# Spreading the next batch's layernorm and Q/K/V projections over the attention loop, with streamed rope tables and per-block residual loads

A Trainium2 kernel in Tile, reviewed for correctness before it was run.

## The reference

~~~python
import numpy as np
import jax
import jax.numpy as jnp
def _softmax(x, axis=-1):
    return jax.nn.softmax(x, axis=axis)
def _gelu(x):
    return jax.nn.gelu(x, approximate=True)
def _silu(x):
    return jax.nn.silu(x)
def _sigmoid(x):
    return jax.nn.sigmoid(x)
def _layernorm(x, axis=-1, eps=1e-05):
    m = jnp.mean(x, axis=axis, keepdims=True)
    v = jnp.var(x, axis=axis, keepdims=True)
    return (x - m) / jnp.sqrt(v + eps)
def _scatter_add(tgt, idx, src, axis=0):
    return tgt.at[idx].add(src)
def _segment_sum(src, seg, n):
    return jax.ops.segment_sum(src, seg, n)
kernel_name = 'mk_seq_preln_d1_jaxref_r4_64e654'
def setup_inputs(seed: int=0):
    np.random.seed(seed)
    _w = jnp.asarray
    def _L0_attn_setup():
        import jax, jax.numpy as jnp
        import numpy as np
        GAMMA = 0.9
        SCALE_BASE = 512.0
        def _xpos(x, downscale=False):
            B, L, D = x.shape
            half = D // 2
            scale_vec = (jnp.arange(0, D, 2, dtype=jnp.float32) + 0.4 * D) / (1.4 * D)
            power = jnp.arange(L, dtype=jnp.float32) / SCALE_BASE
            scale = scale_vec[None, :] ** power[:, None]
            if downscale:
                scale = 1.0 / scale
            inv_freq = 1.0 / 10000.0 ** (jnp.arange(half, dtype=jnp.float32) / half)
            sinusoid = jnp.arange(L, dtype=jnp.float32)[:, None] * inv_freq[None, :]
            sin = jnp.repeat(jnp.sin(sinusoid) * scale, 2, axis=-1)
            cos = jnp.repeat(jnp.cos(sinusoid) * scale, 2, axis=-1)
            x_even = x[..., 0::2]
            x_odd = x[..., 1::2]
            rot = jnp.stack((-x_odd, x_even), axis=-1).reshape(x.shape)
            return x * cos + rot * sin
        def _get_D(seq_len):
            n = jnp.arange(seq_len, dtype=jnp.float32)[:, None]
            m = jnp.arange(seq_len, dtype=jnp.float32)[None, :]
            D = GAMMA ** jnp.abs(n - m)
            return D
        key = jax.random.key(seed)
        k1, k2, k3, k4 = jax.random.split(key, 4)
        B, L, H, Dh = (8, 512, 256, 256)
        X = jax.random.normal(k1, (B, L, H), dtype=jnp.float32)
        W_Q = jax.random.normal(k2, (H, Dh), dtype=jnp.float32) / H
        W_K = jax.random.normal(k3, (H, Dh), dtype=jnp.float32) / H
        W_V = jax.random.normal(k4, (H, Dh), dtype=jnp.float32) / H
        return {'X': X, 'W_Q': W_Q, 'W_K': W_K, 'W_V': W_V}
    _L0_attn_in = _L0_attn_setup()
    def _L0_ffn_setup():
        import jax, jax.numpy as jnp
        import numpy as np
        BLOCK = 16
        _GRID = jnp.array([0.0, 0.5, 1.0, 1.5, 2.0, 3.0, 4.0, 6.0], dtype=jnp.float32)
        _MID = jnp.array([0.25, 0.75, 1.25, 1.75, 2.5, 3.5, 5.0], dtype=jnp.float32)
        def fp4_quant_dequant(x):
            shape = x.shape
            xb = x.reshape(shape[:-1] + (shape[-1] // BLOCK, BLOCK))
            scale = jnp.max(jnp.abs(xb), axis=-1, keepdims=True) / 6.0
            scale = jnp.maximum(scale, jnp.float32(1e-12))
            xn = xb / scale
            idx = jnp.searchsorted(_MID, jnp.abs(xn))
            q = _GRID[idx] * jnp.sign(xn) * scale
            return q.reshape(shape)
        def fp4_linear(x, w):
            xq = fp4_quant_dequant(x)
            wq = fp4_quant_dequant(w)
            return jnp.einsum('bsk,nk->bsn', xq, wq)
        key = jax.random.key(seed)
        k1, k2, k3, k4 = jax.random.split(key, 4)
        H, I = (256, 704)
        x = jax.random.normal(k1, (4, 1024, H), dtype=jnp.float32)
        w_gate = jax.random.normal(k2, (I, H), dtype=jnp.float32) * 0.02
        w_up = jax.random.normal(k3, (I, H), dtype=jnp.float32) * 0.02
        w_down = jax.random.normal(k4, (H, I), dtype=jnp.float32) * 0.02
        return {'x': x, 'w_gate': w_gate, 'w_up': w_up, 'w_down': w_down}
    _L0_ffn_in = _L0_ffn_setup()
    _d = {'L0_attn_X': _L0_attn_in['X'], 'L0_attn_W_Q': _L0_attn_in['W_Q'], 'L0_attn_W_K': _L0_attn_in['W_K'], 'L0_attn_W_V': _L0_attn_in['W_V'], 'L0_ffn_w_gate': _L0_ffn_in['w_gate'], 'L0_ffn_w_up': _L0_ffn_in['w_up'], 'L0_ffn_w_down': _L0_ffn_in['w_down']}
    _x0 = _d['L0_attn_X']
    _d['L0_attn_X'] = jax.random.normal(jax.random.fold_in(jax.random.key(seed), 1), (8, 2048, 256), dtype=_x0.dtype)
    del _x0
    return _d
def reference(L0_attn_X, L0_attn_W_Q, L0_attn_W_K, L0_attn_W_V, L0_ffn_w_gate, L0_ffn_w_up, L0_ffn_w_down):
    def _L0_attn_ref(X, W_Q, W_K, W_V):
        import jax, jax.numpy as jnp
        import numpy as np
        GAMMA = 0.9
        SCALE_BASE = 512.0
        def _xpos(x, downscale=False):
            B, L, D = x.shape
            half = D // 2
            scale_vec = (jnp.arange(0, D, 2, dtype=jnp.float32) + 0.4 * D) / (1.4 * D)
            power = jnp.arange(L, dtype=jnp.float32) / SCALE_BASE
            scale = scale_vec[None, :] ** power[:, None]
            if downscale:
                scale = 1.0 / scale
            inv_freq = 1.0 / 10000.0 ** (jnp.arange(half, dtype=jnp.float32) / half)
            sinusoid = jnp.arange(L, dtype=jnp.float32)[:, None] * inv_freq[None, :]
            sin = jnp.repeat(jnp.sin(sinusoid) * scale, 2, axis=-1)
            cos = jnp.repeat(jnp.cos(sinusoid) * scale, 2, axis=-1)
            x_even = x[..., 0::2]
            x_odd = x[..., 1::2]
            rot = jnp.stack((-x_odd, x_even), axis=-1).reshape(x.shape)
            return x * cos + rot * sin
        def _get_D(seq_len):
            n = jnp.arange(seq_len, dtype=jnp.float32)[:, None]
            m = jnp.arange(seq_len, dtype=jnp.float32)[None, :]
            D = GAMMA ** jnp.abs(n - m)
            return D
        B, L, H = X.shape
        D = _get_D(L)
        Q = _xpos(X @ W_Q)
        K = _xpos(X @ W_K, downscale=True)
        V = X @ W_V
        scores = jnp.einsum('bqd,bkd->bqk', Q, K)
        p_attn = jax.nn.softmax(scores, axis=-1)
        p_attn = p_attn * D[None, :, :]
        return jnp.einsum('bqk,bkv->bqv', p_attn, V)
    def _L0_ffn_ref(x, w_gate, w_up, w_down):
        import jax, jax.numpy as jnp
        import numpy as np
        BLOCK = 16
        _GRID = jnp.array([0.0, 0.5, 1.0, 1.5, 2.0, 3.0, 4.0, 6.0], dtype=jnp.float32)
        _MID = jnp.array([0.25, 0.75, 1.25, 1.75, 2.5, 3.5, 5.0], dtype=jnp.float32)
        def fp4_quant_dequant(x):
            shape = x.shape
            xb = x.reshape(shape[:-1] + (shape[-1] // BLOCK, BLOCK))
            scale = jnp.max(jnp.abs(xb), axis=-1, keepdims=True) / 6.0
            scale = jnp.maximum(scale, jnp.float32(1e-12))
            xn = xb / scale
            idx = jnp.searchsorted(_MID, jnp.abs(xn))
            q = _GRID[idx] * jnp.sign(xn) * scale
            return q.reshape(shape)
        def fp4_linear(x, w):
            xq = fp4_quant_dequant(x)
            wq = fp4_quant_dequant(w)
            return jnp.einsum('bsk,nk->bsn', xq, wq)
        gate = fp4_linear(x, w_gate)
        y = fp4_linear(x, w_up)
        h = jax.nn.silu(gate) * y
        return fp4_linear(h, w_down)
    x = L0_attn_X
    x = x + _L0_attn_ref(_layernorm(x, axis=-1), L0_attn_W_Q, L0_attn_W_K, L0_attn_W_V)
    x = x + _L0_ffn_ref(_layernorm(x, axis=-1), L0_ffn_w_gate, L0_ffn_w_up, L0_ffn_w_down)
    return x
_drawn_inputs = setup_inputs
def setup_inputs(seed=0):
    import zlib
    import numpy as np
    out = dict(_drawn_inputs(seed))
    spreads = {}
    factors = {'L0_attn_W_Q': 25.63, 'L0_attn_W_K': 25.721, 'L0_attn_W_V': 24.952}
    for name, (base, spread) in spreads.items():
        noise = np.random.default_rng([zlib.crc32(name.encode()), seed]).standard_normal(out[name].shape)
        drawn = base * np.exp(spread * noise) if base else spread * noise
        out[name] = jnp.asarray(drawn.astype(out[name].dtype))
    for name, factor in factors.items():
        out[name] = (out[name] * factor).astype(out[name].dtype)
    return out
~~~

## The kernel before

This version passed the check below.

~~~python
from contextlib import ExitStack
import concourse.bass as bass
import concourse.tile as tile
from concourse import mybir
from concourse._compat import with_exitstack
from concourse.bass import ts
from concourse.masks import make_identity
F32 = mybir.dt.float32
BF16 = mybir.dt.bfloat16
AF = mybir.ActivationFunctionType
ALU = mybir.AluOpType
AX = mybir.AxisListType
P = 128
GROUP = 512
BPG = GROUP // P
BAND = 8
QBLK = 16
AHEAD = 2
EPS = 1e-5
SIXTH = 1.0 / 6.0
@with_exitstack
def preln_xpos_retention_fp4_ffn_kernel(
    ctx: ExitStack,
    tc: tile.TileContext,
    x: bass.AP,
    w_q: bass.AP,
    w_k: bass.AP,
    w_v: bass.AP,
    w_gate: bass.AP,
    w_up: bass.AP,
    w_down: bass.AP,
    rope: bass.AP,
    decay: bass.AP,
    out: bass.AP,
):
    nc = tc.nc
    B, L, H = x.shape
    F = w_gate.shape[0]
    HC = H // P
    NB = L // P
    NG = L // GROUP
    FH = F // 2
    FC = -(-F // P)
    WR = 88
    WC = F // WR
    cpool = ctx.enter_context(tc.tile_pool(name="consts", bufs=1))
    act_p = ctx.enter_context(tc.tile_pool(name="acts", bufs=4))
    prob_p = ctx.enter_context(tc.tile_pool(name="probs", bufs=2))
    ffn_p = ctx.enter_context(tc.tile_pool(name="ffn", bufs=2))
    small = ctx.enter_context(tc.tile_pool(name="small", bufs=4))
    ps_s = ctx.enter_context(tc.tile_pool(name="ps_s", bufs=2, space=bass.MemoryType.PSUM))
    ps_t = ctx.enter_context(tc.tile_pool(name="ps_t", bufs=2, space=bass.MemoryType.PSUM))
    ps_m = ctx.enter_context(tc.tile_pool(name="ps_m", bufs=2, space=bass.MemoryType.PSUM))
    x_tiles = {}
    def load_x(b, g):
        if b >= B:
            return
        t = act_p.tile([P, BPG, H], F32, tag="x", bufs=5, name=f"x_{b}_{g}")
        nc.sync.dma_start(
            t, x[b, g * GROUP : (g + 1) * GROUP, :].rearrange("(c p) d -> p c d", p=P)
        )
        x_tiles[b, g] = t
    load_x(0, 0)
    ident = cpool.tile([P, P], F32, name="ident")
    make_identity(nc, ident)
    neg_half = cpool.tile([P, BPG], F32, name="neg_half")
    nc.gpsimd.memset(neg_half, -0.5)
    w_pair = {}
    for name, src in (("q", w_q), ("k", w_k)):
        raw = prob_p.tile([P, L], F32, tag="p", name=f"w{name}_raw")[:, : HC * H]
        raw = raw.rearrange("p (c d) -> p c d", c=HC)
        nc.sync.dma_start(raw, src.rearrange("(c p) d -> p c d", p=P))
        t = cpool.tile([P, HC, 2, H // 2], F32, name=f"w{name}_pair")
        for half in range(2):
            nc.vector.tensor_copy(t[:, :, half, :], raw[:, :, half::2])
        w_pair[name] = t
    wv_sb = cpool.tile([P, HC, H], F32, name="wv_sb")
    nc.sync.dma_start(wv_sb, w_v.rearrange("(c p) d -> p c d", p=P))
    rope_sb = cpool.tile([P, 4, L], F32, name="rope_sb")
    for g in range(NG):
        nc.sync.dma_start(
            rope_sb[:, :, ts(g, GROUP)],
            rope[:, :, g * GROUP : (g + 1) * GROUP].rearrange("t p l -> p t l"),
        )
        if g + 1 < NG:
            load_x(0, g + 1)
    decay_sb = cpool.tile([P, 2 * BAND + 1, P], F32, name="decay_sb")
    nc.sync.dma_start(decay_sb, decay)
    wg_t = cpool.tile([P, HC, F], F32, name="wg_t")
    wu_t = cpool.tile([P, HC, F], F32, name="wu_t")
    wd_t = cpool.tile([P, FC, H], F32, name="wd_t")
    def layernorm_scale(mv, n, name):
        r = small.tile([P, BPG], F32, tag="rstd", name=f"rstd_{name}")
        nc.vector.tensor_scalar(r[:, :n], mv[:, :n, 1], EPS, None, ALU.add)
        nc.gpsimd.tensor_tensor(r[:, :n], r[:, :n], neg_half[:, :n], ALU.pow)
        return r
    def fp4_normalize(t, rows, n, name):
        nb = n // QBLK
        v = t[:rows, :n]
        v3 = v.rearrange("p (k e) -> p k e", e=QBLK)
        amax = small.tile([P, F // QBLK], F32, tag="amax", bufs=2, name=f"amax_{name}")[:rows, :nb]
        y = small.tile([P, F // QBLK], F32, tag="sixth", bufs=2, name=f"sixth_{name}")[:rows, :nb]
        res = small.tile([P, F // QBLK], F32, tag="res", bufs=2, name=f"res_{name}")[:rows, :nb]
        scale = small.tile([P, F // QBLK], F32, tag="scale", name=f"scale_{name}")[:rows, :nb]
        inv = small.tile([P, F // QBLK], F32, tag="inv", bufs=2, name=f"inv_{name}")[:rows, :nb]
        nc.vector.tensor_reduce(amax, v3, AX.X, ALU.max, apply_absolute_value=True)
        nc.vector.tensor_scalar(y, amax, SIXTH, None, ALU.mult)
        nc.vector.scalar_tensor_tensor(res, y, -4.0, amax, ALU.mult, ALU.add)
        nc.vector.scalar_tensor_tensor(res, y, -2.0, res, ALU.mult, ALU.add)
        nc.vector.scalar_tensor_tensor(scale, res, SIXTH, y, ALU.mult, ALU.add)
        nc.vector.tensor_scalar(scale, scale, 1e-12, None, ALU.max)
        nc.vector.reciprocal(inv, scale)
        nc.gpsimd.tensor_tensor(
            v3, v3, inv.unsqueeze(2).broadcast_to([rows, nb, QBLK]), ALU.mult
        )
        mag = ffn_p.tile([P, F], F32, tag="mag", name=f"mag_{name}")[:rows, :n]
        sgn = ffn_p.tile([P, F], BF16, tag="sgn", name=f"sgn_{name}")[:rows, :n]
        nc.scalar.activation(mag, v, AF.Abs)
        nc.scalar.activation(sgn, v, AF.Sign)
        return v3, mag, sgn, scale, name
    def fp4_round(v3, mag, sgn, scale, name):
        rows, nb, _ = v3.shape
        n = nb * QBLK
        lo = ffn_p.tile([P, F], BF16, tag="lo", bufs=1, name=f"lo_{name}")[:rows, :n]
        hi = ffn_p.tile([P, F], BF16, tag="hi", name=f"hi_{name}")[:rows, :n]
        nc.vector.tensor_scalar(hi, mag, 5.0, 2.0, ALU.is_gt, ALU.mult)
        for mid in (3.5, 2.5):
            nc.vector.scalar_tensor_tensor(hi, mag, mid, hi, ALU.is_gt, ALU.add)
        nc.vector.tensor_scalar(lo, mag, 1.75, None, ALU.is_gt)
        for mid in (1.25, 0.75, 0.25):
            nc.vector.scalar_tensor_tensor(lo, mag, mid, lo, ALU.is_gt, ALU.add)
        nc.vector.scalar_tensor_tensor(hi, lo, 0.5, hi, ALU.mult, ALU.add)
        nc.gpsimd.tensor_tensor(hi, hi, sgn, ALU.mult)
        nc.gpsimd.tensor_tensor(
            v3,
            hi.rearrange("p (k e) -> p k e", e=QBLK),
            scale.unsqueeze(2).broadcast_to([rows, nb, QBLK]),
            ALU.mult,
        )
    def ffn_weights():
        for name, src, dst in (("g", w_gate, wg_t), ("u", w_up, wu_t)):
            raw = prob_p.tile([P, L], F32, tag="p", name=f"w{name}_rows")
            nc.sync.dma_start(
                raw[:WR, : WC * H].rearrange("p (c k) -> p c k", c=WC),
                src.rearrange("(c p) k -> p c k", p=WR),
            )
            for c2 in range(WC // 2):
                fp4_round(*fp4_normalize(raw[:, c2 * 2 * H : (c2 + 1) * 2 * H], WR, 2 * H, f"w{name}{c2}"))
                pt = ps_t.tile([P, 512], F32, tag="t", name=f"pt_w{name}{c2}")
                for kc in range(HC):
                    for j in range(2):
                        nc.tensor.transpose(
                            pt[:, (kc * 2 + j) * WR : (kc * 2 + j + 1) * WR],
                            raw[:WR, (c2 * 2 + j) * H + kc * P : (c2 * 2 + j) * H + (kc + 1) * P],
                            ident[:WR, :WR],
                        )
                nc.scalar.copy(
                    dst[:, :, c2 * 2 * WR : (c2 + 1) * 2 * WR],
                    pt[:, : HC * 2 * WR].rearrange("p (k r) -> p k r", k=HC),
                )
        raw = prob_p.tile([P, L], F32, tag="p", name="wd_rows")
        nc.sync.dma_start(
            raw[:, : HC * F].rearrange("p (c k) -> p c k", c=HC),
            w_down.rearrange("(c p) k -> p c k", p=P),
        )
        for c in range(HC):
            fp4_round(*fp4_normalize(raw[:, c * F : (c + 1) * F], P, F, f"wd{c}"))
        for fc in range(FC):
            w = min(P, F - fc * P)
            pt = ps_t.tile([P, 512], F32, tag="t", name=f"pt_wd{fc}")
            for c in range(HC):
                nc.tensor.transpose(
                    pt[:w, ts(c, P)], raw[:, c * F + fc * P : c * F + fc * P + w], ident
                )
            nc.scalar.copy(wd_t[:w, fc, :], pt[:w, :H])
    qt, kt, vt = {}, {}, {}
    def project(b, g):
        xt = x_tiles[b, g]
        mv = small.tile([P, BPG, 2], F32, tag="mv4", bufs=2, name=f"mv_{b}_{g}")
        for c in range(BPG):
            st = small.tile([P, 6], F32, tag="st", name=f"st_{b}_{g}_{c}")
            nc.vector.bn_stats(st, xt[:, c, :])
            nc.vector.bn_aggr(mv[:, c, :], st)
        rstd = layernorm_scale(mv, BPG, f"a{b}_{g}")
        xn_t = act_p.tile([P, HC, GROUP], F32, tag="xn_t", bufs=2, name=f"xnt_{b}_{g}")
        for c2 in range(BPG // 2):
            pt = ps_t.tile([P, HC, 2, P], F32, tag="t", name=f"pt_x_{b}_{g}_{c2}")
            for j in range(2):
                c = c2 * 2 + j
                xn = ffn_p.tile([P, H], F32, tag="xn", bufs=1, name=f"xn_{b}_{g}_{c}")
                nc.vector.tensor_scalar(
                    xn, xt[:, c, :], mv[:, c, 0:1], rstd[:, c : c + 1], ALU.subtract, ALU.mult
                )
                for hc in range(HC):
                    nc.tensor.transpose(pt[:, hc, j, :], xn[:, ts(hc, P)], ident)
            nc.scalar.copy(
                xn_t[:, :, c2 * 2 * P : (c2 + 1) * 2 * P], pt.rearrange("p h j t -> p h (j t)")
            )
        for name, dst, row in (("q", qt, 0), ("k", kt, 2)):
            cos = rope_sb[:, row, ts(g, GROUP)]
            sin = rope_sb[:, row + 1, ts(g, GROUP)]
            pp = ps_s.tile([P, 2, GROUP], F32, tag="s", name=f"pp_{name}_{b}_{g}")
            for half in range(2):
                for hc in range(HC):
                    nc.tensor.matmul(
                        pp[:, half, :],
                        w_pair[name][:, hc, half, :],
                        xn_t[:, hc, :],
                        start=(hc == 0),
                        stop=(hc == HC - 1),
                    )
            t = act_p.tile([P, 2, GROUP], F32, tag=f"{name}t", name=f"{name}t_{b}_{g}")
            for half, (op, other) in enumerate(((ALU.subtract, 1), (ALU.add, 0))):
                rot = act_p.tile([P, GROUP], F32, tag="rot", bufs=2, name=f"rot_{name}{half}_{b}_{g}")
                nc.vector.tensor_tensor(t[:, half, :], pp[:, half, :], cos, ALU.mult)
                nc.vector.tensor_tensor(rot, pp[:, other, :], sin, ALU.mult)
                nc.gpsimd.tensor_tensor(t[:, half, :], t[:, half, :], rot, op)
            dst[b, g] = t
        v = act_p.tile([P, BPG, H], F32, tag="vt", name=f"v_{b}_{g}")
        for c2 in range(BPG // 2):
            pv = ps_m.tile([P, 2, H], F32, tag="m", name=f"pv_{b}_{g}_{c2}")
            for j in range(2):
                for hc in range(HC):
                    nc.tensor.matmul(
                        pv[:, j, :],
                        xn_t[:, hc, ts(c2 * 2 + j, P)],
                        wv_sb[:, hc, :],
                        start=(hc == 0),
                        stop=(hc == HC - 1),
                    )
            nc.scalar.copy(v[:, c2 * 2 : (c2 + 1) * 2, :], pv)
        vt[b, g] = v
    raw_scores, prob = {}, {}
    def scores(n):
        b, i = divmod(n, NB)
        q = qt[b, i // BPG]
        pss = []
        m2 = small.tile([P, 2], F32, tag="m2", name=f"m2_{n}")
        for half in range(2):
            ps = ps_s.tile([P, 2, GROUP], F32, tag="s", name=f"s_{n}_{half}")
            for dc in range(2):
                for j in range(2):
                    nc.tensor.matmul(
                        ps[:, j, :],
                        q[:, dc, ts(i % BPG, P)],
                        kt[b, half * 2 + j][:, dc, :],
                        start=(dc == 0),
                        stop=(dc == 1),
                    )
            nc.vector.tensor_reduce(m2[:, half : half + 1], ps, AX.XY, ALU.max)
            pss.append(ps)
        nmax = small.tile([P, 1], F32, tag="nmax", name=f"nmax_{n}")
        nc.vector.tensor_reduce(nmax, m2, AX.X, ALU.max, negate=True)
        raw_scores[n] = (pss, nmax)
    def exponentials(n):
        pss, nmax = raw_scores.pop(n)
        pr = prob_p.tile([P, L], F32, tag="p", name=f"p_{n}")
        sums = small.tile([P, 2], F32, tag="sums", name=f"sums_{n}")
        for half in range(2):
            nc.scalar.activation(
                pr[:, half * 2 * GROUP : (half + 1) * 2 * GROUP],
                pss[half].rearrange("p j k -> p (j k)"),
                AF.Exp,
                bias=nmax,
                accum_out=sums[:, half : half + 1],
            )
        prob[n] = (pr, sums)
    mid = {}
    turned = {}
    def chunks_of(n):
        i = n % NB
        lo, hi = max(0, i - BAND), min(NB - 1, i + BAND)
        return [range(j, min(j + BPG, hi + 1)) for j in range(lo, hi + 1, BPG)]
    def turn_p(n, c):
        chunks, pr = chunks_of(n), prob[n][0]
        if c >= len(chunks):
            return
        pt = ps_t.tile([P, BPG, P], F32, tag="t", name=f"pt_p_{n}_{c}")
        for j, k in enumerate(chunks[c]):
            nc.tensor.transpose(pt[:, j, :], pr[:, ts(k, P)], ident)
        p_t = prob_p.tile([P, BPG, P], F32, tag="p_t", bufs=4, name=f"p_t_{n}_{c}")
        d0, w = chunks[c][0] - n % NB + BAND, len(chunks[c])
        nc.vector.tensor_tensor(
            p_t[:, :w, :], pt[:, :w, :], decay_sb[:, d0 : d0 + w, :], ALU.mult
        )
        turned[n, c] = p_t
    def attend(n):
        b, i = divmod(n, NB)
        chunks = chunks_of(n)
        po = ps_m.tile([P, H], F32, tag="m", name=f"o_{n}")
        for c, keys in enumerate(chunks):
            turn_p(n, c + AHEAD)
            p_t = turned.pop((n, c))
            for j, k in enumerate(keys):
                nc.tensor.matmul(
                    po,
                    p_t[:, j, :],
                    vt[b, k // BPG][:, k % BPG, :],
                    start=(k == chunks[0][0]),
                    stop=(k == chunks[-1][-1]),
                )
        _, sums = prob.pop(n)
        rs = small.tile([P, 1], F32, tag="rs", name=f"rs_{n}")
        nc.vector.tensor_tensor(rs, sums[:, 0:1], sums[:, 1:2], ALU.add)
        nc.vector.reciprocal(rs, rs)
        x1 = ffn_p.tile([P, H], F32, tag="x1", bufs=4, name=f"x1_{n}")
        nc.vector.scalar_tensor_tensor(
            x1, po, rs, x_tiles[b, i // BPG][:, i % BPG, :], ALU.mult, ALU.add
        )
        st = small.tile([P, 6], F32, tag="st", name=f"st2_{n}")
        mv = small.tile([P, 1, 2], F32, tag="mv1", bufs=2, name=f"mv2_{n}")
        nc.vector.bn_stats(st, x1)
        nc.vector.bn_aggr(mv[:, 0, :], st)
        rstd = layernorm_scale(mv, 1, f"f{n}")
        xq = ffn_p.tile([P, H], F32, tag="xq", name=f"xq_{n}")
        nc.vector.tensor_scalar(xq, x1, mv[:, 0, 0:1], rstd[:, 0:1], ALU.subtract, ALU.mult)
        mid[n] = (x1, xq)
        return fp4_normalize(xq, P, H, f"x{n}")
    hid = {}
    def turn_xq(n):
        x1, xq = mid.pop(n)
        pt = ps_t.tile([P, HC, P], F32, tag="t", name=f"pt_xq_{n}")
        for hc in range(HC):
            nc.tensor.transpose(pt[:, hc, :], xq[:, ts(hc, P)], ident)
        xq_t = ffn_p.tile([P, HC, P], F32, tag="xq_t", bufs=1, name=f"xq_t_{n}")
        nc.scalar.copy(xq_t, pt)
        mid[n] = (x1, xq_t)
    def gate_up(n):
        x1, xq_t = mid.pop(n)
        pss = []
        for what, w in (("gate", wg_t), ("up", wu_t)):
            ps = ps_s.tile([P, 2, GROUP], F32, tag="s", name=f"{what}_{n}")
            for hc in range(HC):
                for half in range(2):
                    nc.tensor.matmul(
                        ps[:, half, :FH],
                        xq_t[:, hc, :],
                        w[:, hc, ts(half, FH)],
                        start=(hc == 0),
                        stop=(hc == HC - 1),
                    )
            pss.append(ps[:, :, :FH])
        sl = ffn_p.tile([P, 2, FH], F32, tag="silu", bufs=1, name=f"silu_{n}")
        nc.scalar.activation(sl, pss[0], AF.Silu)
        h = ffn_p.tile([P, F], F32, tag="h", name=f"h_{n}")
        nc.vector.tensor_tensor(h.rearrange("p (j f) -> p j f", j=2), pss[1], sl, ALU.mult)
        hid[n] = (x1, h)
        return fp4_normalize(h, P, F, f"h{n}")
    def turn_h(n):
        x1, h = hid.pop(n)
        h_t = ffn_p.tile([P, FC, P], F32, tag="h_t", bufs=1, name=f"h_t_{n}")
        for f0 in range(0, FC, 4):
            nf = min(4, FC - f0)
            pt = ps_t.tile([P, 4, P], F32, tag="t", name=f"pt_h_{n}_{f0}")
            full = 0
            for j in range(nf):
                w = min(P, F - (f0 + j) * P)
                full += w == P
                nc.tensor.transpose(
                    pt[:w, j, :], h[:, (f0 + j) * P : (f0 + j) * P + w], ident
                )
            nc.scalar.copy(h_t[:, f0 : f0 + full, :], pt[:, :full, :])
            if full < nf:
                w = F - (FC - 1) * P
                nc.scalar.copy(h_t[:w, FC - 1, :], pt[:w, nf - 1, :])
        hid[n] = (x1, h_t)
    def down(n):
        b, i = divmod(n, NB)
        x1, h_t = hid.pop(n)
        pd = ps_m.tile([P, H], F32, tag="m", name=f"d_{n}")
        for fc in range(FC):
            w = min(P, F - fc * P)
            nc.tensor.matmul(
                pd, h_t[:w, fc, :], wd_t[:w, fc, :], start=(fc == 0), stop=(fc == FC - 1)
            )
        o = ffn_p.tile([P, H], F32, tag="o", name=f"out_{n}")
        nc.vector.tensor_tensor(o, pd, x1, ALU.add)
        nc.sync.dma_start(out[b, ts(i, P), :], o)
    total = B * NB
    def feed_forward(n, more, halves):
        if 0 <= n - 3 < total:
            turn_h(n - 3)
        if 0 <= n - 2 < total:
            halves.append(gate_up(n - 2))
        more(1)
        for half in halves:
            fp4_round(*half)
        more(2)
        if 0 <= n - 3 < total:
            down(n - 3)
        more(3)
    for n in range(total + 3):
        b, i = divmod(n, NB)
        if n < total and i == 0:
            if n:
                for c in range(AHEAD):
                    turn_p(n - 1, c)
                turn_xq(n - 2)
            halves = [attend(n - 1)] if n else []
            project(b, 0)
            feed_forward(n, lambda g: project(b, g), halves)
            load_x(b + 1, 0)
            scores(n)
            exponentials(n)
            if n == 0:
                ffn_weights()
            continue
        if n - 1 < total:
            for c in range(AHEAD):
                turn_p(n - 1, c)
        if n < total:
            scores(n)
        if 0 <= n - 2 < total:
            turn_xq(n - 2)
        if n < total:
            exponentials(n)
        halves = []
        if n - 1 < total:
            halves.append(attend(n - 1))
            bp, ip = divmod(n - 1, NB)
            if ip % BPG == BPG - 1 and ip // BPG + 1 < NG:
                load_x(bp + 1, ip // BPG + 1)
        feed_forward(n, lambda g: None, halves)
def _rope_tables(np, L, D):
    f4 = np.float32
    half = D // 2
    at = np.arange(L, dtype=f4)
    base = ((np.arange(0, D, 2, dtype=f4) + f4(0.4 * D)) / f4(1.4 * D)).astype(np.float64)
    power = (at / f4(512.0)).astype(np.float64)
    scale = (base[:, None] ** power[None, :]).astype(f4)
    expo = (np.arange(half, dtype=f4) / f4(half)).astype(np.float64)
    inv_freq = f4(1.0) / (10000.0**expo).astype(f4)
    angle = (inv_freq[:, None] * at[None, :]).astype(np.float64)
    cos, sin = np.cos(angle).astype(f4), np.sin(angle).astype(f4)
    inverse = f4(1.0) / scale
    return np.ascontiguousarray(np.stack([cos * scale, sin * scale, cos * inverse, sin * inverse]))
def _decay_blocks(np):
    at = np.arange(P)
    away = np.arange(-BAND, BAND + 1) * P
    d = np.abs(away[None, :, None] + at[:, None, None] - at[None, None, :])
    return (np.float64(np.float32(0.9)) ** d).astype(np.float32)
_INS = [
    "L0_attn_X", "L0_attn_W_Q", "L0_attn_W_K", "L0_attn_W_V",
    "L0_ffn_w_gate", "L0_ffn_w_up", "L0_ffn_w_down",
]
def kernel(**inputs):
    import numpy as _np
    import concourse.bacc as _bacc
    from concourse.bass_utils import run_bass_kernel_spmd as _run
    nc = _bacc.Bacc("TRN2", target_bir_lowering=False, num_devices=1)
    given = {name: _np.ascontiguousarray(inputs[name]) for name in _INS}
    shape = given["L0_attn_X"].shape
    given["rope"] = _rope_tables(_np, shape[1], shape[2])
    given["decay"] = _decay_blocks(_np)
    arrays, args = {}, []
    for name, a in given.items():
        arrays[f"in_{name}_dram"] = a
        args.append(
            nc.dram_tensor(f"in_{name}_dram", a.shape, mybir.dt.from_np(a.dtype), kind="ExternalInput").ap()
        )
    args.append(nc.dram_tensor("out_0_dram", shape, F32, kind="ExternalOutput").ap())
    with tile.TileContext(nc) as tc:
        preln_xpos_retention_fp4_ffn_kernel(tc, *args)
    r = _run(nc, [arrays], core_ids=[0])
    return r.results[0]["out_0_dram"]
~~~

## The change

The change removes the projection burst at each batch boundary. Batch 0 is projected up front. After that, every block iteration runs one of four parts (normalize, V, K, Q) for a 512-token group four groups ahead, so projection work overlaps the current batch's attention and feed-forward. The resident rope table becomes a double-buffered per-group load and the residual rows are reloaded per block. The SBUF this frees pays for deeper K, Q and V rings.

~~~diff
--- before.py
+++ after.py
@@ -50,18 +50,25 @@
     small = ctx.enter_context(tc.tile_pool(name="small", bufs=4))
     ps_s = ctx.enter_context(tc.tile_pool(name="ps_s", bufs=2, space=bass.MemoryType.PSUM))
     ps_t = ctx.enter_context(tc.tile_pool(name="ps_t", bufs=2, space=bass.MemoryType.PSUM))
     ps_m = ctx.enter_context(tc.tile_pool(name="ps_m", bufs=2, space=bass.MemoryType.PSUM))
-    x_tiles = {}
-    def load_x(b, g):
-        if b >= B:
+    groups, residual = {}, {}
+    def load_group(k):
+        if k >= B * NG:
             return
-        t = act_p.tile([P, BPG, H], F32, tag="x", bufs=5, name=f"x_{b}_{g}")
-        nc.sync.dma_start(
-            t, x[b, g * GROUP : (g + 1) * GROUP, :].rearrange("(c p) d -> p c d", p=P)
-        )
-        x_tiles[b, g] = t
-    load_x(0, 0)
+        b, g = divmod(k, NG)
+        at = slice(g * GROUP, (g + 1) * GROUP)
+        xt = act_p.tile([P, BPG, H], F32, tag="x", bufs=2, name=f"x_{k}")
+        nc.sync.dma_start(xt, x[b, at, :].rearrange("(c p) d -> p c d", p=P))
+        tables = act_p.tile([P, 4, GROUP], F32, tag="rope", bufs=2, name=f"rope_{k}")
+        nc.sync.dma_start(tables, rope[:, :, at].rearrange("t p l -> p t l"))
+        groups[k] = (xt, tables)
+    def load_residual(n):
+        b, i = divmod(n, NB)
+        t = act_p.tile([P, H], F32, tag="xr", bufs=3, name=f"xr_{n}")
+        nc.sync.dma_start(t, x[b, ts(i, P), :])
+        residual[n] = t
+    load_group(0)
     ident = cpool.tile([P, P], F32, name="ident")
     make_identity(nc, ident)
     neg_half = cpool.tile([P, BPG], F32, name="neg_half")
     nc.gpsimd.memset(neg_half, -0.5)
@@ -75,16 +82,9 @@
             nc.vector.tensor_copy(t[:, :, half, :], raw[:, :, half::2])
         w_pair[name] = t
     wv_sb = cpool.tile([P, HC, H], F32, name="wv_sb")
     nc.sync.dma_start(wv_sb, w_v.rearrange("(c p) d -> p c d", p=P))
-    rope_sb = cpool.tile([P, 4, L], F32, name="rope_sb")
-    for g in range(NG):
-        nc.sync.dma_start(
-            rope_sb[:, :, ts(g, GROUP)],
-            rope[:, :, g * GROUP : (g + 1) * GROUP].rearrange("t p l -> p t l"),
-        )
-        if g + 1 < NG:
-            load_x(0, g + 1)
+    load_group(1)
     decay_sb = cpool.tile([P, 2 * BAND + 1, P], F32, name="decay_sb")
     nc.sync.dma_start(decay_sb, decay)
     wg_t = cpool.tile([P, HC, F], F32, name="wg_t")
     wu_t = cpool.tile([P, HC, F], F32, name="wu_t")
@@ -173,53 +173,57 @@
                     pt[:w, ts(c, P)], raw[:, c * F + fc * P : c * F + fc * P + w], ident
                 )
             nc.scalar.copy(wd_t[:w, fc, :], pt[:w, :H])
     qt, kt, vt = {}, {}, {}
-    def project(b, g):
-        xt = x_tiles[b, g]
-        mv = small.tile([P, BPG, 2], F32, tag="mv4", bufs=2, name=f"mv_{b}_{g}")
+    normed = {}
+    def normalize(k):
+        xt = groups[k][0]
+        mv = small.tile([P, BPG, 2], F32, tag="mv4", bufs=2, name=f"mv_{k}")
         for c in range(BPG):
-            st = small.tile([P, 6], F32, tag="st", name=f"st_{b}_{g}_{c}")
+            st = small.tile([P, 6], F32, tag="st", name=f"st_{k}_{c}")
             nc.vector.bn_stats(st, xt[:, c, :])
             nc.vector.bn_aggr(mv[:, c, :], st)
-        rstd = layernorm_scale(mv, BPG, f"a{b}_{g}")
-        xn_t = act_p.tile([P, HC, GROUP], F32, tag="xn_t", bufs=2, name=f"xnt_{b}_{g}")
+        rstd = layernorm_scale(mv, BPG, f"a{k}")
+        xn_t = act_p.tile([P, HC, GROUP], F32, tag="xn_t", bufs=1, name=f"xnt_{k}")
         for c2 in range(BPG // 2):
-            pt = ps_t.tile([P, HC, 2, P], F32, tag="t", name=f"pt_x_{b}_{g}_{c2}")
+            pt = ps_t.tile([P, HC, 2, P], F32, tag="t", name=f"pt_x_{k}_{c2}")
             for j in range(2):
                 c = c2 * 2 + j
-                xn = ffn_p.tile([P, H], F32, tag="xn", bufs=1, name=f"xn_{b}_{g}_{c}")
+                xn = ffn_p.tile([P, H], F32, tag="xn", bufs=2, name=f"xn_{k}_{c}")
                 nc.vector.tensor_scalar(
                     xn, xt[:, c, :], mv[:, c, 0:1], rstd[:, c : c + 1], ALU.subtract, ALU.mult
                 )
                 for hc in range(HC):
                     nc.tensor.transpose(pt[:, hc, j, :], xn[:, ts(hc, P)], ident)
             nc.scalar.copy(
                 xn_t[:, :, c2 * 2 * P : (c2 + 1) * 2 * P], pt.rearrange("p h j t -> p h (j t)")
             )
-        for name, dst, row in (("q", qt, 0), ("k", kt, 2)):
-            cos = rope_sb[:, row, ts(g, GROUP)]
-            sin = rope_sb[:, row + 1, ts(g, GROUP)]
-            pp = ps_s.tile([P, 2, GROUP], F32, tag="s", name=f"pp_{name}_{b}_{g}")
-            for half in range(2):
-                for hc in range(HC):
-                    nc.tensor.matmul(
-                        pp[:, half, :],
-                        w_pair[name][:, hc, half, :],
-                        xn_t[:, hc, :],
-                        start=(hc == 0),
-                        stop=(hc == HC - 1),
-                    )
-            t = act_p.tile([P, 2, GROUP], F32, tag=f"{name}t", name=f"{name}t_{b}_{g}")
-            for half, (op, other) in enumerate(((ALU.subtract, 1), (ALU.add, 0))):
-                rot = act_p.tile([P, GROUP], F32, tag="rot", bufs=2, name=f"rot_{name}{half}_{b}_{g}")
-                nc.vector.tensor_tensor(t[:, half, :], pp[:, half, :], cos, ALU.mult)
-                nc.vector.tensor_tensor(rot, pp[:, other, :], sin, ALU.mult)
-                nc.gpsimd.tensor_tensor(t[:, half, :], t[:, half, :], rot, op)
-            dst[b, g] = t
-        v = act_p.tile([P, BPG, H], F32, tag="vt", name=f"v_{b}_{g}")
+        normed[k] = xn_t
+    def project_rotated(k, name, dst, row, bufs):
+        tables, xn_t = groups[k][1], normed[k]
+        cos, sin = tables[:, row, :], tables[:, row + 1, :]
+        pp = ps_s.tile([P, 2, GROUP], F32, tag="s", name=f"pp_{name}_{k}")
+        for half in range(2):
+            for hc in range(HC):
+                nc.tensor.matmul(
+                    pp[:, half, :],
+                    w_pair[name][:, hc, half, :],
+                    xn_t[:, hc, :],
+                    start=(hc == 0),
+                    stop=(hc == HC - 1),
+                )
+        t = act_p.tile([P, 2, GROUP], F32, tag=f"{name}t", bufs=bufs, name=f"{name}t_{k}")
+        for half, (op, other) in enumerate(((ALU.subtract, 1), (ALU.add, 0))):
+            rot = act_p.tile([P, GROUP], F32, tag="rot", bufs=2, name=f"rot_{name}{half}_{k}")
+            nc.vector.tensor_tensor(t[:, half, :], pp[:, half, :], cos, ALU.mult)
+            nc.vector.tensor_tensor(rot, pp[:, other, :], sin, ALU.mult)
+            nc.gpsimd.tensor_tensor(t[:, half, :], t[:, half, :], rot, op)
+        dst[divmod(k, NG)] = t
+    def project_v(k):
+        xn_t = normed[k]
+        v = act_p.tile([P, BPG, H], F32, tag="vt", bufs=6, name=f"v_{k}")
         for c2 in range(BPG // 2):
-            pv = ps_m.tile([P, 2, H], F32, tag="m", name=f"pv_{b}_{g}_{c2}")
+            pv = ps_m.tile([P, 2, H], F32, tag="m", name=f"pv_{k}_{c2}")
             for j in range(2):
                 for hc in range(HC):
                     nc.tensor.matmul(
                         pv[:, j, :],
@@ -228,9 +232,15 @@
                         start=(hc == 0),
                         stop=(hc == HC - 1),
                     )
             nc.scalar.copy(v[:, c2 * 2 : (c2 + 1) * 2, :], pv)
-        vt[b, g] = v
+        vt[divmod(k, NG)] = v
+    PARTS = (
+        normalize,
+        project_v,
+        lambda k: project_rotated(k, "k", kt, 2, 2 * NG),
+        lambda k: project_rotated(k, "q", qt, 0, NG + 1),
+    )
     raw_scores, prob = {}, {}
     def scores(n):
         b, i = divmod(n, NB)
         q = qt[b, i // BPG]
@@ -304,9 +314,9 @@
         nc.vector.tensor_tensor(rs, sums[:, 0:1], sums[:, 1:2], ALU.add)
         nc.vector.reciprocal(rs, rs)
         x1 = ffn_p.tile([P, H], F32, tag="x1", bufs=4, name=f"x1_{n}")
         nc.vector.scalar_tensor_tensor(
-            x1, po, rs, x_tiles[b, i // BPG][:, i % BPG, :], ALU.mult, ALU.add
+            x1, po, rs, residual.pop(n), ALU.mult, ALU.add
         )
         st = small.tile([P, 6], F32, tag="st", name=f"st2_{n}")
         mv = small.tile([P, 1, 2], F32, tag="mv1", bufs=2, name=f"mv2_{n}")
         nc.vector.bn_stats(st, x1)
@@ -376,52 +386,42 @@
         o = ffn_p.tile([P, H], F32, tag="o", name=f"out_{n}")
         nc.vector.tensor_tensor(o, pd, x1, ALU.add)
         nc.sync.dma_start(out[b, ts(i, P), :], o)
     total = B * NB
-    def feed_forward(n, more, halves):
-        if 0 <= n - 3 < total:
-            turn_h(n - 3)
-        if 0 <= n - 2 < total:
-            halves.append(gate_up(n - 2))
-        more(1)
-        for half in halves:
-            fp4_round(*half)
-        more(2)
-        if 0 <= n - 3 < total:
-            down(n - 3)
-        more(3)
+    for g in range(NG):
+        for part in PARTS:
+            part(g)
+        load_group(g + 2)
     for n in range(total + 3):
         b, i = divmod(n, NB)
-        if n < total and i == 0:
-            if n:
-                for c in range(AHEAD):
-                    turn_p(n - 1, c)
-                turn_xq(n - 2)
-            halves = [attend(n - 1)] if n else []
-            project(b, 0)
-            feed_forward(n, lambda g: project(b, g), halves)
-            load_x(b + 1, 0)
-            scores(n)
-            exponentials(n)
-            if n == 0:
-                ffn_weights()
-            continue
-        if n - 1 < total:
+        if n - 1 < total and n:
             for c in range(AHEAD):
                 turn_p(n - 1, c)
         if n < total:
+            load_residual(n)
             scores(n)
         if 0 <= n - 2 < total:
             turn_xq(n - 2)
         if n < total:
             exponentials(n)
+        if n == 0:
+            ffn_weights()
         halves = []
-        if n - 1 < total:
+        if 0 <= n - 1 < total:
             halves.append(attend(n - 1))
-            bp, ip = divmod(n - 1, NB)
-            if ip % BPG == BPG - 1 and ip // BPG + 1 < NG:
-                load_x(bp + 1, ip // BPG + 1)
-        feed_forward(n, lambda g: None, halves)
+        k = NG + n // BPG
+        if k < B * NG:
+            PARTS[n % BPG](k)
+            if n % BPG == BPG - 1:
+                load_group(k + 2)
+        if 0 <= n - 3 < total:
+            turn_h(n - 3)
+        if 0 <= n - 2 < total:
+            halves.append(gate_up(n - 2))
+        for half in halves:
+            fp4_round(*half)
+        if 0 <= n - 3 < total:
+            down(n - 3)
 def _rope_tables(np, L, D):
     f4 = np.float32
     half = D // 2
     at = np.arange(L, dtype=f4)
~~~

## The check

The check is the build for the chip, then a run in the instruction-level simulator with its race detector on. The run must end, and the outputs must be finite and agree with the reference within bounds. The ways it can end:

A. it passes
B. a data race: two accesses to the same memory (SBUF, PSUM or DRAM) that nothing orders, a PSUM bank conflict among them
C. a semaphore race: a wait that different increments can meet, or an increment or clear that is not ordered with a wait and can change what the wait sees
D. deadlock or hang: instructions wait on each other for ever, whether the build finds the cycle, the simulator stops, or the run times out
E. NaN or inf turns up in an output or on the way
F. wrong values: finite, but they differ from the reference by more than the check allows
G. a read of memory that was never written or still holds another tile's data, or an access out of bounds
H. the build refuses the kernel: no space, an operand or instruction that the hardware rules do not allow, or a check of the builder such as low-precision accumulation
I. the chip stops the program with an error

## The review, before the run

**SBUF space.** Consts lose the 32768-byte `rope_sb`. In `acts`, per partition: x 2×4096, rope 2×8192, xr 3×1024, xn_t 4096, kt 8×4096, qt 5×4096, rot 2×2048 and vt 6×4096 make 113664 bytes, against 81920 before. `xn` gains 1024. The two sums cancel: about 209.7 KB before and after, below the roughly 208 KiB that the Trainium skill's SBUF page gives as usable. A seventh vt slot (4096 more) would not fit.

**Input rings.** `load_group(k + 2)` follows the Q part of group k, the last reader of that group's rope tile, so two slots suffice. `xr` is loaded at n and consumed by `attend(n)` at n+1; three slots suffice.

**K ring, 8 slots.** K group k is written at n = 4k−14 and reuses group k−8. K group 8 is written at n=18, and group 0 was last read by `scores(15)`. Safe.

**Q ring, 5 slots.** Q group k is written at n = 4k−13. Group k−5 was last read at n = 4k−17. Safe.

**V ring, 6 slots.** This is the place that deserves the least trust.
- `PARTS[n % BPG](k)` with `k = NG + n // BPG` writes v_4 at n=1, v_5 at n=5 and v_6 at n=9. The prologue already holds v_0 to v_3, so v_6 is the seventh tile of `tag="vt", bufs=6`.
- `chunks_of` starts at `max(0, i - BAND)`. Block 11 therefore starts at key block 3, and `vt[b, k // BPG]` with k=3 is v_0. `attend(11)` is traced at n=12.
- At n=9, v_0 is still needed by `attend(9)`, `attend(10)` and `attend(11)`. v_1 to v_3 are needed up to `attend(15)`, and v_4 and v_5 belong to the next batch. No slot is free, so seven are required. v_7 at n=13 has the same trouble, since v_1 lives until `attend(15)` at n=16.

**Whether v_6 can simply wait.** Its first write is `nc.scalar.copy(v[:, c2 * 2 : (c2 + 1) * 2, :], pv)`. Until that copy runs, `pv_6_0` and `pv_6_1` stay in the PSUM tag "m".
- That tag has two slots (`ps_m`, bufs=2). Its order in the code is o_8, pv_6_0, pv_6_1, d_6, o_9, d_7, o_10, d_8, o_11.
- Tiles of one tag are first written in code order, so d_6 needs a slot held by a pv tile.
- The pv tiles wait for v_6, v_6 waits for v_0, and v_0 waits for o_11, which is queued behind d_6 in the same tag.
- This is a closed cycle. Reordering other ready work cannot open it. The slot allocator should find it while the kernel is built.

**Other tags.** `p` keeps the old order: p_0, then the FFN weight rows, then p_1. `xn_t` with one slot is released by the Q part before the next normalize. `t` tiles drain through readers that do not depend on later tiles of their tag, and `s` has two slots, enough for both halves of a block's scores, which the first half's reader needs through `nmax`, apart from the V cycle.

**Edges of the loop.** `n - 1 < total and n` skips n=0. `0 <= n - 1 < total` guards `attend`. k stops at 31, at n=108 to 111. The tail n=128 to 130 finds every dictionary key it pops.

**Races and PSUM.** Ordering is generated from tile accesses, and no manual semaphore is used. Accumulation groups and bank shapes match the version that passed.

**Numerics.** The arithmetic is unchanged: same tables, same projections, and the same residual rows reloaded from `x`. An early release of v_0 would give wrong data, but release depends on all accessors.

A 2%, B 1%, C 0.5%, D 92%, E 0.5%, F 1%, G 1%, H 1.5%, I 0.5%

Forecast: D

## The result

The version deadlocked.

~~~text
DeadlockException: Deadlock detected!
Tile x_9_3549 (needed by I-3550, InstDMACopy from kernel.py::61) is waiting for a slot of tag 'x' of pool 'acts' (bufs=2); all of that tag's slots are held by x_7_2004, x_8_2796.
Tile xr_12_2891 (needed by I-2892, InstDMACopy from kernel.py::68) is waiting for a slot of tag 'xr' of pool 'acts' (bufs=3); all of that tag's slots are held by xr_10_2507, xr_11_2698, xr_9_2315.
Tile v_6_2403 (needed by I-2409, InstTensorCopy from kernel.py::235) is waiting for a slot of tag 'vt' of pool 'acts' (bufs=6); all of that tag's slots are held by v_0_148, v_1_230, v_2_312, v_3_394, v_4_945, v_5_1611.
Tile d_6_2483 (needed by I-2484, InstMatmult from kernel.py::383) is waiting for a slot of tag 'm' of pool 'ps_m' (bufs=2); all of that tag's slots are held by pv_6_0_2404, pv_6_1_2410.
Tile h_t_7_2607 (needed by I-2613, InstTensorCopy from kernel.py::372) is waiting for a slot of tag 'h_t' of pool 'ffn' (bufs=1); all of that tag's slots are held by h_t_6_2416.
Tile pt_p_10_0_2684 (needed by I-2685, InstMatmult from kernel.py::290) is waiting for a slot of tag 't' of pool 'ps_t' (bufs=2); all of that tag's slots are held by pt_h_7_0_2608, pt_h_7_4_2614.
Tile rope_9_3551 (needed by I-3552, InstDMACopy from kernel.py::63) is waiting for a slot of tag 'rope' of pool 'acts' (bufs=2); all of that tag's slots are held by rope_7_2006, rope_8_2798.
If the tiles on a line above must be live at the same time, raise bufs= for their tag or give some of them another tag.
  line 462, in kernel: with tile.TileContext(nc) as tc:
~~~

## The repair

A later version passed the same check. Against the failing version:

~~~diff
--- before.py
+++ after.py
@@ -13,7 +13,7 @@
 P = 128
 GROUP = 512
 BPG = GROUP // P
-BAND = 8
+BAND = 7
 QBLK = 16
 AHEAD = 2
 EPS = 1e-5
@@ -236,9 +236,9 @@
         vt[divmod(k, NG)] = v
     PARTS = (
         normalize,
-        project_v,
         lambda k: project_rotated(k, "k", kt, 2, 2 * NG),
         lambda k: project_rotated(k, "q", qt, 0, NG + 1),
+        project_v,
     )
     raw_scores, prob = {}, {}
     def scores(n):
~~~

## Which parts matter

Each of these was run through the same check:

- only the part of the repair at lines 16 to 16 (from `BAND = 8`) of the failing version: deadlocked, as before
- only the part of the repair at lines 239 to 242 (from `project_v,`) of the failing version: deadlocked, as before

## Why

**The fault.** The V ring has one slot too few for the order in which the parts run: `v = act_p.tile([P, BPG, H], F32, tag="vt", bufs=6, name=f"v_{k}")`, with `project_v` second in `PARTS` and `BAND = 8`.

**When v_6 is written.** In the loop, `k = NG + n // BPG` and `PARTS[n % BPG](k)` put `project_v(k)` at n = 4(k−4)+1. The prologue makes v_0 to v_3, n=1 makes v_4, n=5 makes v_5, and n=9 makes v_6, the seventh tile of the tag.

**When v_0 is last read.** `lo, hi = max(0, i - BAND), min(NB - 1, i + BAND)` makes block 11 start at key block 3, which lies in v_0. `attend(11)` is traced at n=12, after v_6 in code order. v_1 to v_3 are read until `attend(15)`, and v_4 and v_5 belong to the next batch. Nothing can be freed earlier, as the tool says: v_6 waits while v_0 to v_5 hold all six slots.

**Why waiting never ends.** At n=9 the tag "m" takes o_8, then pv_6_0 and pv_6_1, then d_6. o_9, o_10 and o_11 follow at n=10 to 12, and `ps_m` has two slots.
- pv_6_0 and pv_6_1 are released only by `nc.scalar.copy(v[:, c2 * 2 : (c2 + 1) * 2, :], pv)`, which waits for v_6.
- d_6 comes after them and waits for their slots. This is the tool's "d_6" line.
- o_9 to o_11 come after d_6 in the same tag, so `attend(9)` to `attend(11)` cannot run and v_0 is not released.

**The other lines follow from this.**
- h_t_6 waits for its reader `down(6)`, so h_t_7, traced at n=10, gets no slot. Its sources pt_h_7_0 and pt_h_7_4 then hold tag "t", and pt_p_10_0 of n=11 waits for them.
- xr_9 to xr_11 wait for their `attend` calls, so xr_12 waits.
- x_9 and rope_9 are issued by `load_group(k + 2)` at n=15, and they wait for tiles whose readers lie beyond the stall.

**The repair.** Both parts are needed, and the two separate runs decide this.
- With `project_v` moved to the last place, v_k is written at n = 4(k−4)+3, so v_6 comes at n=11, after `attend(10)`. With `BAND = 8`, v_0 is still needed by `attend(11)` at n=12, so that run deadlocked.
- With `BAND = 7`, v_0's last reader is `attend(10)` at n=11. With the old order v_6 still came at n=9, so that run deadlocked too.
- With both, `halves.append(attend(n - 1))` at n=11 precedes the part that writes v_6. v_7 at n=15 likewise follows `attend(14)`, the last reader of v_1. The pattern repeats in later batches with no trip to spare.

This cures the lifetime conflict rather than hiding it. The K and Q lambdas move up one place only because V moved. K group 8 at n=17 still follows `scores(15)`, and Q group 5 at n=6 still follows `scores(3)`.

`BAND = 7` does alter the computation. It drops further keys, all at least 897 tokens away, whose decay weight is at most 0.9^897, near 1e-41. The repaired version passed the check.

**Not settled.** The messages of the two part runs are not printed. By count, `bufs=7` also clears the ring without either change, but about 209,700 bytes per partition plus 4096 exceeds the limit of about 212,800 (about 208 KiB). With `BAND = 7` the decay table shrinks by 1024 bytes and seven slots would just fit. Neither was run.

## On a chip

No program reached a chip: the exception comes from the build, at `with tile.TileContext(nc) as tc:`. The code shows that the demand is real, since v_6 has no free place while `attend(9)` to `attend(11)` still read v_0; a hand-placed version that reused v_0's bytes at n=9 would feed the wrong V rows to those blocks (not run).

## The review in hindsight

The forecast was right, and the tool's lines for v_6 and d_6 match its cycle. The deciding step was setting two trip numbers against each other: v_6 written at n=9, and v_0 read until "`attend(11)` is traced at n=12". The second was following the blocked copy into tag "m", where "d_6 needs a slot held by a pv tile". That turned a mere wait into a closed cycle.

It called three `xr` slots and two `x` and rope slots sufficient, although all three tags appear in the message. This holds up: those tiles wait because the `attend` calls and later parts never run, and the repair leaves their counts alone.

One flaw is of wording. "about 209.7 KB before and after, below the roughly 208 KiB" mixes units; in bytes it is about 209,700 against about 212,800. Also, "seven are required" no longer holds once both the order and the band are changed. The repair keeps six by moving `project_v` and narrowing `BAND` together.

## What to carry to other kernels

When work for the next batch is moved into the current batch's loop, write down for each ring the trip of the new tile's first write and the trip of the last read of the tile whose slot it takes. Check whether the read comes first in code order, including the order of calls within one trip. If it does not, follow the source buffer of the blocked write: here a two-slot PSUM tag shared with the reader's output closed the cycle. Changing the write's place and the reader's reach may each fall short alone, as the two part runs show, so count again with both. A shorter reach changes the computation, so check what the result loses by it.
